# A change to a kernel

A Trainium2 kernel in Tile for eight cores. Each change is traced through the code before it is run; then its result is given, and at the end why.

## The inputs

From the reference program:

~~~python
kernel_name = 'mk_flamingo_gated_d1_seqx_r4_1da69b'
~~~

The reference program's inputs, by name, type and shape, before any split over the cores:

~~~text
x: bfloat16 [4, 512, 512]
ctx_512: bfloat16 [4, 512, 128]
g_xattn: bfloat16 [1]
g_ffn: bfloat16 [1]
L0_xattn_W_k: bfloat16 [128, 128]
L0_xattn_b_k: bfloat16 [128]
L0_xattn_ln_gamma: bfloat16 [512]
L0_xattn_ln_beta: bfloat16 [512]
L0_ffn_gate_w: bfloat16 [512, 7]
L0_ffn_expert_bias: bfloat16 [7]
L0_ffn_shared_w1: bfloat16 [1, 512, 512]
L0_ffn_shared_w2: bfloat16 [1, 256, 512]
L0_ffn_routed_w1: bfloat16 [7, 512, 512]
L0_ffn_routed_w2: bfloat16 [7, 256, 512]
~~~

## The kernel

This version passes the check below.

~~~python
import concourse.bass as bass
import concourse.tile as tile
from concourse import mybir
from concourse.libnrt import PhysicalAddress, get_dma_mask_from_physical, logical_to_physical_core_id
F32 = mybir.dt.float32
BF16 = mybir.dt.bfloat16
ACT = mybir.ActivationFunctionType
ALU = mybir.AluOpType
AX = mybir.AxisListType
EN = mybir.EngineType
PSUM = bass.MemoryType.PSUM
GROUPS = [list(range(8))]
D = 512
C = 128
E = 8
CAP = 292
NT = 16
ROUNDS = 6
def input_shard_spec():
    return {
        "x": (("core_a", "core_b"), "hbm", None),
        "ctx_512": (("core_a", "core_b"), None, None),
    }
def kernel(tc, ins, outs):
    nc = tc.nc
    x_d = ins["x"]
    ctx_d = ins["ctx_512"]
    out = outs[0]
    with (
        tc.tile_pool(name="const", bufs=1) as cp,
        tc.tile_pool(name="big", bufs=1) as bp,
        tc.tile_pool(name="work", bufs=2) as wp,
    ):
        ctx_s = cp.tile([128, 4, C], BF16, name="ctx_s")
        wk_s = cp.tile([128, C], BF16, name="wk_s")
        x_s = cp.tile([128, 2, D], BF16, name="x_s")
        gam = cp.tile([128, D], BF16, name="gam")
        beta = cp.tile([128, D], BF16, name="beta")
        g12 = cp.tile([128, 2], BF16, name="g12")
        gw = cp.tile([128, 4, 7], BF16, name="gw")
        ebias = cp.tile([128, 7], BF16, name="ebias")
        w1_tiles = {(a, b): bp.tile([128, b - a, 4, D], BF16, name=f"w1_{a}")
                    for a, b in ((7, 8), (0, 1), (1, 2), (2, 3), (3, 4), (4, 5), (5, 7))}
        w1 = {e: w[:, e - a, :, :] for (a, b), w in w1_tiles.items() for e in range(a, b)}
        order = [7, 0, 1, 2, 3, 4, 5, 6]
        w2_tiles = {(a, b): bp.tile([128, 2 * (b - a), D], BF16, name=f"w2_{a}")
                    for a, b in ((7, 8), (0, 2), (2, 7))}
        w2 = {e: w[:, 2 * (e - a):2 * (e - a) + 2, :] for (a, b), w in w2_tiles.items() for e in range(a, b)}
        def load_w2(engine, a, b):
            src = ins["L0_ffn_shared_w2"][:] if a == 7 else ins["L0_ffn_routed_w2"][a:b]
            engine.dma_start(out=w2_tiles[a, b][:], in_=src.rearrange("e (k p) f -> p (e k) f", p=128))
        with tc.manual_schedule(engines={EN.SP, EN.Activation}):
            nc.scalar.dma_start(out=wk_s[:], in_=ins["L0_xattn_W_k"][:, :])
            nc.sync.dma_start(out=ctx_s[:], in_=ctx_d[0].rearrange("(p c) f -> p c f", c=4))
            nc.sync.dma_start(out=x_s[:], in_=x_d[0].rearrange("(p t) f -> p t f", t=2))
            nc.sync.dma_start(out=g12[:, 0:1], in_=ins["g_xattn"][:].partition_broadcast(128))
            nc.sync.dma_start(out=gam[:], in_=ins["L0_xattn_ln_gamma"][:].partition_broadcast(128))
            nc.sync.dma_start(out=beta[:], in_=ins["L0_xattn_ln_beta"][:].partition_broadcast(128))
            nc.sync.dma_start(out=gw[:], in_=ins["L0_ffn_gate_w"][:, :].rearrange("(p c) e -> p c e", c=4))
            nc.sync.dma_start(out=g12[:, 1:2], in_=ins["g_ffn"][:].partition_broadcast(128))
            nc.sync.dma_start(out=ebias[:], in_=ins["L0_ffn_expert_bias"][:].partition_broadcast(128))
            for (a, b), w in w1_tiles.items():
                src = ins["L0_ffn_shared_w1"][:] if a == 7 else ins["L0_ffn_routed_w1"][a:b]
                nc.sync.dma_start(out=w[:], in_=src.rearrange("e (p c) f -> p e c f", c=4))
            load_w2(nc.sync, 7, 8)
        ident = cp.tile([128, 128], BF16, name="ident")
        identf = cp.tile([128, 128], F32, name="identf")
        sel = cp.tile([128, 2, 128], BF16, name="sel")
        lane = cp.tile([128, NT], BF16, name="lane")
        grid = cp.tile([128, NT], F32, name="grid")
        step1 = cp.tile([128, 1], F32, name="step1")
        junk3 = cp.tile([128, NT], F32, name="junk3")
        score = cp.tile([128, 2, 8], F32, name="score")
        lg = cp.tile([128, 2, 8], F32, name="lg")
        ones = cp.tile([128, 128], BF16, name="ones")
        lo = cp.tile([128, 1], F32, name="lo")
        acc = cp.tile([128, 1], F32, name="acc")
        steps = cp.tile([128, ROUNDS], F32, name="steps")
        negm = cp.tile([128, 1], BF16, name="negm")
        w8 = cp.tile([128, 256], BF16, name="w8")
        dum = cp.tile([128, D], BF16, name="dum")
        pieces = [(t, a, a + 256) for t in range(2) for a in (0, 256)]
        every = [bp.tile([128, 8, b - a], BF16, name=f"every{i}") for i, (t, a, b) in enumerate(pieces)]
        groups = [[(0, 4), (4, 8)], [(0, 4), (4, 8)], [(0, 4), (4, 6), (6, 8)], [(0, 3), (3, 6), (6, 8)]]
        arrivals = sum(len(g) for g in groups)
        sc = cp.tile([128, 256], F32, name="sc")
        t8 = cp.tile([8, 1], F32, name="t8")
        with tc.manual_schedule(engines={EN.Pool, EN.DVE, EN.Activation}):
            nc.vector.memset(dum[:], 0.0)
            nc.scalar.preload_act_table_set("natural_log_exp_and_others")
            nc.gpsimd.memset(ident[:], 0.0)
            nc.gpsimd.affine_select(out=ident[:], in_=ident[:], compare_op=ALU.not_equal, fill=1.0,
                                    base=0, pattern=[[-1, 128]], channel_multiplier=1)
            nc.gpsimd.iota(grid[:], pattern=[[1, NT]], base=1, channel_multiplier=0,
                           allow_small_or_imprecise_dtypes=True)
            nc.vector.memset(ones[:], 1.0)
            nc.vector.memset(negm[:], -1.0 / D)
            nc.vector.memset(score[:], 0.0)
            nc.vector.memset(lg[:], -3.0e38)
            nc.vector.memset(lo[:], 0.0)
            nc.vector.memset(acc[:], 0.0)
            for n in range(ROUNDS):
                nc.gpsimd.memset(steps[:, n:n + 1], 1.0 / 16 ** (n + 1))
            nc.gpsimd.tensor_copy(identf[:], ident[:])
            nc.gpsimd.tensor_copy(sel[:], ident[:, 0:2].unsqueeze(2).to_broadcast([128, 2, 128]))
            nc.gpsimd.memset(w8[:], 0.0)
        x1 = cp.tile([128, 2, D], F32, name="x1")
        xhT = cp.tile([128, 4, 256], BF16, name="xhT")
        s8 = cp.tile([8, 256], F32, name="s8")
        kv = cp.tile([128, 4, C], BF16, name="kv")
        kvgT = cp.tile([128, D], BF16, name="kvgT")
        Cm = cp.tile([128, C], BF16, name="Cm")
        xT = cp.tile([128, 4, 256], BF16, name="xT")
        oT = cp.tile([128, 256], BF16, name="oT")
        ctxT = cp.tile([128, 4, 128], BF16, name="ctxT")
        ctxg = cp.tile([128, D], BF16, name="ctxg")
        wkT = cp.tile([128, C], BF16, name="wkT")
        negmean = cp.tile([128, 1], F32, name="negmean")
        th = cp.tile([128, 2], F32, name="th")
        st = cp.tile([128, 4, 6], F32, name="st")
        mv = cp.tile([128, 2, 2], F32, name="mv")
        epsv = cp.tile([128, 2], F32, name="epsv")
        mu = cp.tile([128, 2], F32, name="mu")
        nmu = cp.tile([128, 2], F32, name="nmu")
        tq = cp.tile([128, 1], F32, name="tq")
        s0 = cp.tile([128, 2], F32, name="s0")
        xm = cp.tile([128, 2, D], BF16, name="xm")
        base = cp.tile([128, 2, 7], F32, name="base")
        csum = cp.tile([128, 7], F32, name="csum")
        prod = cp.tile([128, 256], BF16, name="prod")
        vv = cp.tile([128, 2], F32, name="vv")
        r = cp.tile([128, 2], F32, name="r")
        rinv = cp.tile([128, 2], F32, name="rinv")
        diag = cp.tile([128, 2, 128], BF16, name="diag")
        eT = cp.tile([128, 4, 256], BF16, name="eT")
        ex = cp.tile([128, 2, D], BF16, name="ex")
        junk = cp.tile([128, 2, D], BF16, name="junk")
        junk2 = cp.tile([128, D], BF16, name="junk2")
        mx = cp.tile([128, 2], F32, name="mx")
        nb = cp.tile([128, 2], F32, name="nb")
        sm = cp.tile([128, 2], F32, name="sm")
        cf = cp.tile([128, 2], F32, name="cf")
        s1 = cp.tile([128, 2], F32, name="s1")
        s2 = cp.tile([128, 2], F32, name="s2")
        vr = cp.tile([128, 2], F32, name="vr")
        rs = cp.tile([128, 2], F32, name="rs")
        lnv = cp.tile([128, 2], F32, name="lnv")
        tmp = cp.tile([128, 2, 7], F32, name="tmp")
        top = cp.tile([128, 2, 8], F32, name="top")
        af = cp.tile([128, 2, 7], F32, name="af")
        nxt = cp.tile([128, 1], F32, name="nxt")
        dg = cp.tile([128, 2, 128], BF16, name="dg")
        dgc = cp.tile([128, 2, 128], BF16, name="dgc")
        rsb = cp.tile([128, 256], BF16, name="rsb")
        xuT = cp.tile([128, 4, 256], BF16, name="xuT")
        cmp = cp.tile([128, 256], BF16, name="cmp")
        cnt = cp.tile([128, 1], BF16, name="cnt")
        ge = cp.tile([128, NT], F32, name="ge")
        wb = cp.tile([128, 8, 256], BF16, name="wb")
        hT = [bp.tile([128, 2, 256], BF16, name=f"hT_{e}") for e in range(E)]
        with (
            tc.tile_pool(name="ps", bufs=1, space=PSUM) as ps,
            tc.collective(replica_groups=GROUPS, shared_outs=[sc[:], t8[:], *(ev[:, 1:8, :] for ev in every)],
                          sems=3 + arrivals) as cc,
        ):
            def bank(shape, dtype, name, tag, bufs=1):
                return ps.tile(shape, dtype, name=name, tag=tag, bufs=bufs)
            def hbank(shape, dtype, name):
                return bank(shape, dtype, name, "h", 4)
            def keep_warm(n):
                ps_d = bank([128, D], F32, "ps_d", "d")
                for _ in range(n):
                    nc.tensor.matmul(ps_d[:], dum[:, 0:128], dum[:], start=True, stop=True)
            with tc.manual_schedule(engines={EN.PE, EN.DVE, EN.Activation, EN.Pool, EN.SP}):
                keep_warm(5)
                with nc.allow_low_precision("zeros and ones"):
                    nc.vector.tensor_reduce(lane[:], ident[:].rearrange("p (g j) -> p j g", j=NT), axis=AX.X, op=ALU.add)
                nc.vector.scalar_tensor_tensor(junk3[:], lane[:], 1.0, grid[:], op0=ALU.mult, op1=ALU.mult, accum_out=step1[:])
                ps_wk = bank([128, 128], BF16, "ps_wk", "s")
                ps_ct = [hbank([128, 2, 128], BF16, f"ps_ct{j}") for j in range(2)]
                ps_m = bank([128, 1], F32, "ps_m", "c")
                for c in range(4):
                    nc.tensor.matmul(ps_m[:], ctx_s[:, c, :], negm[:], start=(c == 0), stop=(c == 3))
                for c in range(4):
                    nc.tensor.transpose(ps_ct[c // 2][:, c % 2, :], ctx_s[:, c, :], ident[:])
                nc.tensor.transpose(ps_wk[:], wk_s[:], ident[:])
                nc.vector.tensor_copy(negmean[:], ps_m[:])
                nc.vector.tensor_scalar(ctxT[:, 0:2, :], ps_ct[0][:], negmean[:], None, op0=ALU.add)
                nc.scalar.copy(wkT[:], ps_wk[:])
                nc.scalar.activation(ctxT[:, 2:4, :], ps_ct[1][:], ACT.Identity, bias=negmean[:])
                nc.gpsimd.tensor_tensor(ctxg[:].rearrange("k (p c) -> k c p", c=4), ctxT[:],
                                        gam[:].rearrange("k (p c) -> k c p", c=4), op=ALU.mult)
                ps_xTa = hbank([128, 2, 2, 128], BF16, "ps_xTa")
                ps_xTb = bank([128, 1, 2, 128], BF16, "ps_xTb", "s")
                ps_xTc = bank([128, 1, 2, 128], BF16, "ps_xTc", "d")
                ps_kva = hbank([128, 2, C], F32, "ps_kva")
                ps_kvb = hbank([128, 2, C], F32, "ps_kvb")
                def x_up(c):
                    for t in range(2):
                        nc.tensor.transpose((ps_xTa, ps_xTa, ps_xTb, ps_xTc)[c][:, c % 2 if c < 2 else 0, t, :], x_s[:, t, c::4], ident[:])
                def stats(j):
                    nc.vector.bn_stats(st[:, j, :], x_s[:, j // 2, (j % 2) * 256:(j % 2 + 1) * 256])
                x_up(0)
                x_up(1)
                for c in range(4):
                    nc.tensor.matmul((ps_kva, ps_kvb)[c // 2][:, c % 2, :], ctxT[:, c, :], wkT[:], start=True, stop=True)
                x_up(2)
                x_up(3)
                stats(0)
                nc.vector.tensor_copy(xT[:, 0:2, :], ps_xTa[:].rearrange("p c t i -> p c (t i)"))
                nc.scalar.copy(kv[:, 0:2, :], ps_kva[:])
                nc.scalar.copy(kv[:, 2:4, :], ps_kvb[:])
                nc.scalar.copy(xT[:, 2:3, :], ps_xTb[:].rearrange("p c t i -> p c (t i)"))
                stats(1)
                stats(2)
                nc.vector.tensor_copy(xT[:, 3:4, :], ps_xTc[:].rearrange("p c t i -> p c (t i)"))
                stats(3)
                nc.scalar.activation(th[:], g12[:], ACT.Exp, scale=2.0)
                ps_C = bank([128, C], F32, "ps_C", "c")
                ps_kvT = hbank([128, D], F32, "ps_kvT")
                ps_o = [bank([128, 128], F32, "ps_o0", "o"), hbank([128, 128], F32, "ps_o1")]
                for c in range(4):
                    nc.tensor.matmul(ps_C[:], kv[:, c, :], kv[:, c, :], start=(c == 0), stop=(c == 3))
                for c in range(4):
                    for t in range(2):
                        nc.tensor.matmul(ps_o[t][:], kv[:, c, :], xT[:, c, t * 128:(t + 1) * 128], start=(c == 0), stop=(c == 3))
                nc.tensor.matmul(ps_kvT[:], wkT[:], ctxg[:], start=True, stop=True)
                nc.scalar.mul(Cm[:], ps_C[:], 1.0 / D)
                nc.vector.tensor_scalar(th[:], th[:], 1.0, None, op0=ALU.add)
                nc.vector.tensor_copy(oT[:, 0:128], ps_o[0][:])
                nc.scalar.copy(oT[:, 128:256], ps_o[1][:])
                nc.scalar.copy(kvgT[:], ps_kvT[:])
                ps_Co = bank([128, 256], F32, "ps_Co", "o")
                ps_xg = bank([128, 3, 8], F32, "ps_xg", "s")
                ps_V = [bank([128, 1], F32, "ps_V", "c")[:], ps_xg[:, 2, 7:8]]
                nc.tensor.matmul(ps_Co[:], Cm[:], oT[:], start=True, stop=True)
                keep_warm(1)
                nc.vector.reciprocal(th[:], th[:])
                for t in range(2):
                    nc.vector.bn_aggr(mv[:, t, :], st[:, 2 * t:2 * t + 2, :].rearrange("p a b -> p (a b)"))
                for t in range(2):
                    sl = slice(t * 128, (t + 1) * 128)
                    nc.vector.tensor_tensor(prod[:, sl], ps_Co[:, sl], oT[:, sl], op=ALU.mult)
                    nc.tensor.matmul(ps_V[t], prod[:, sl], ones[:, 0:1], start=True, stop=True)
                    if t == 0:
                        nc.vector.tensor_scalar(epsv[:], mv[:, :, 1], 1e-5, 1e-6 * D, op0=ALU.add, op1=ALU.mult)
                def log_v(t):
                    nc.scalar.activation(vv[:, t:t + 1], ps_V[t], ACT.Ln, bias=epsv[:, t:t + 1])
                def exp_v(dst, t, sign):
                    nc.scalar.activation(dst[:, t:t + 1], vv[:, t:t + 1], ACT.Exp, scale=0.5 * sign)
                log_v(0)
                exp_v(rinv, 0, 1)
                log_v(1)
                exp_v(r, 0, -1)
                exp_v(rinv, 1, 1)
                exp_v(r, 1, -1)
                nc.vector.tensor_scalar(th[:], th[:], -2.0, 1.0, op0=ALU.mult, op1=ALU.add)
                nc.vector.scalar_tensor_tensor(mu[:], th[:, 0:1].to_broadcast([128, 2]), 1.0 / D, mv[:, :, 0],
                                               op0=ALU.mult, op1=ALU.add)
                nc.vector.tensor_scalar(nmu[:], mu[:], -1.0, None, op0=ALU.mult)
                ps_t = [hbank([128, D], F32, f"ps_t{t}") for t in range(2)]
                for t in range(2):
                    nc.tensor.matmul(ps_t[t][:], oT[:, t * 128:(t + 1) * 128], kvgT[:], start=True, stop=False)
                for t in range(2):
                    nc.vector.tensor_scalar(diag[:, t, :], ident[:], rinv[:, t:t + 1], None, op0=ALU.mult)
                for t in range(2):
                    nc.scalar.activation(xm[:, t, :], x_s[:, t, :], ACT.Identity, bias=nmu[:, t:t + 1])
                nc.gpsimd.tensor_scalar(tq[:], th[:, 0:1], th[:, 0:1], 1.0 / (D * D), op0=ALU.mult, op1=ALU.mult)
                nc.gpsimd.tensor_scalar(s0[:], mv[:, :, 1], tq[:], 1e-5, op0=ALU.add, op1=ALU.add)
                for t in range(2):
                    nc.tensor.matmul(ps_t[t][:], diag[:, t, :], beta[:], start=False, stop=True)
                for t in range(2):
                    for c in range(4):
                        nc.tensor.matmul(ps_xg[:, t, 0:7], xT[:, c, t * 128:(t + 1) * 128], gw[:, c, :],
                                         start=(c == 0), stop=(c == 3))
                for c in range(4):
                    nc.tensor.matmul(ps_xg[:, 2, 0:7], ones[:], gw[:, c, :], start=(c == 0), stop=(c == 3))
                keep_warm(4)
                for t in range(2):
                    nc.vector.tensor_reduce(mx[:, t:t + 1], ps_t[t][:], axis=AX.X, op=ALU.max)
                    nc.vector.scalar_tensor_tensor(nb[:, t:t + 1], mx[:, t:t + 1], -1.0, r[:, t:t + 1],
                                                   op0=ALU.mult, op1=ALU.mult)
                nc.vector.tensor_copy(csum[:], ps_xg[:, 2, 0:7])
                for t in range(2):
                    nc.vector.scalar_tensor_tensor(base[:, t, :], csum[:], nmu[:, t:t + 1], ps_xg[:, t, 0:7],
                                                   op0=ALU.mult, op1=ALU.add)
                ps_e = bank([128, 2, 4, 128], BF16, "ps_e", "o")
                ps_g = bank([128, 2, 8], F32, "ps_g", "c")
                ps_s = bank([8, 256], F32, "ps_s", "s")
                ps_h = [[hbank([128, 2, 128], F32, f"ps_h{t}{j}") for j in range(2)] for t in range(2)]
                def part_x(t, j):
                    for c in range(2):
                        nc.tensor.matmul(ps_h[t][j][:, c, :], xm[:, t, 2 * j + c::4], ident[:], start=(c == 0), stop=False)
                def part_e(t):
                    for j in range(2):
                        for c in range(2):
                            nc.tensor.matmul(ps_h[t][j][:, c, :], ex[:, t, 2 * j + c::4], dgc[:, t, :],
                                             start=False, stop=(c == 1))
                def exp_up(t):
                    for c in range(4):
                        nc.tensor.transpose(ps_e[:, t, c, :], ex[:, t, c::4], ident[:])
                def put(engine, t, j):
                    dst = xuT[:, 2 * j:2 * j + 2, t * 128:(t + 1) * 128]
                    if engine is nc.scalar:
                        engine.copy(dst, ps_h[t][j][:])
                    else:
                        engine.tensor_copy(dst, ps_h[t][j][:])
                part_x(0, 0)
                part_x(0, 1)
                for t in range(2):
                    nc.scalar.activation(ex[:, t, :], ps_t[t][:], ACT.Exp, bias=nb[:, t:t + 1], scale=r[:, t:t + 1],
                                         accum_out=sm[:, t:t + 1])
                    if t == 0:
                        exp_up(0)
                        part_x(1, 0)
                    else:
                        part_x(1, 1)
                    nc.vector.reciprocal(cf[:, t:t + 1], sm[:, t:t + 1])
                    nc.vector.tensor_scalar(dgc[:, t, :], ident[:], cf[:, t:t + 1], th[:, 0:1], op0=ALU.mult, op1=ALU.mult)
                    nc.vector.tensor_tensor(cf[:, t:t + 1], cf[:, t:t + 1], th[:, 0:1], op=ALU.mult)
                    if t == 0:
                        part_e(0)
                for c in (0, 1):
                    nc.scalar.copy(xuT[:, c, 0:128], ps_h[0][0][:, c, :])
                put(nc.scalar, 0, 1)
                def square(t):
                    nc.scalar.activation(junk[:, t, :], ex[:, t, :], ACT.Square, scale=D ** -0.5, accum_out=s2[:, t:t + 1])
                def cross(t):
                    nc.vector.scalar_tensor_tensor(junk2[:], ex[:, t, :], 2.0 / D, xm[:, t, :],
                                                   op0=ALU.mult, op1=ALU.mult, accum_out=s1[:, t:t + 1])
                square(0)
                cross(0)
                ph = [bank([128, 2, 256], F32, f"ph0{half}", "ds"[half]) for half in range(2)]
                for c in range(4):
                    if c == 1:
                        part_e(1)
                        put(nc.vector, 1, 0)
                        put(nc.scalar, 1, 1)
                    for half in range(2):
                        for f in range(2):
                            col = (2 * (1 - half) + f) * 128
                            nc.tensor.matmul(ph[half][:, f, 0:128], w1[7][:, c, col:col + 128], xuT[:, c, 0:128],
                                             start=(c == 0 and f == 0), stop=(c == 3 and f == 1))
                exp_up(1)
                square(1)
                cross(1)
                nc.gpsimd.tensor_scalar(vr[:, 0:1], s2[:, 0:1], cf[:, 0:1], s1[:, 0:1], op0=ALU.mult, op1=ALU.add)
                nc.gpsimd.tensor_scalar(vr[:, 0:1], vr[:, 0:1], cf[:, 0:1], s0[:, 0:1], op0=ALU.mult, op1=ALU.add)
                nc.vector.scalar_tensor_tensor(vr[:, 1:2], s2[:, 1:2], cf[:, 1:2], s1[:, 1:2], op0=ALU.mult, op1=ALU.add)
                nc.vector.scalar_tensor_tensor(vr[:, 1:2], vr[:, 1:2], cf[:, 1:2], s0[:, 1:2], op0=ALU.mult, op1=ALU.add)
                nc.scalar.copy(eT[:, :, 0:128], ps_e[:, 0])
                nc.scalar.activation(lnv[:], vr[:], ACT.Ln)
                nc.scalar.activation(rs[:], lnv[:], ACT.Exp, scale=-0.5)
                nc.vector.tensor_copy(eT[:, :, 128:256], ps_e[:, 1])
                for t in range(2):
                    nc.gpsimd.tensor_scalar(x1[:, t, :], ex[:, t, :], cf[:, t:t + 1], None, op0=ALU.mult)
                    nc.gpsimd.tensor_tensor(x1[:, t, :], x1[:, t, :], x_s[:, t, :], op=ALU.add)
                def gates(t):
                    for c in range(4):
                        nc.tensor.matmul(ps_g[:, t, 0:7], eT[:, c, t * 128:(t + 1) * 128], gw[:, c, :],
                                         start=(c == 0), stop=(c == 3))
                for t in range(2):
                    nc.vector.tensor_scalar(dg[:, t, :], ident[:], rs[:, t:t + 1], None, op0=ALU.mult)
                ps_r = {}
                def norm(t):
                    if t == 0:
                        ps_r[0] = bank([128, 256], F32, "ps_r", "d")
                    nc.tensor.matmul(ps_r[0][:, t * 128:(t + 1) * 128], ones[:], dg[:, t, :], start=True, stop=True)
                def logits():
                    nc.scalar.copy(rsb[:], ps_r[0][:])
                    for t in range(2):
                        nc.vector.scalar_tensor_tensor(tmp[:, t, :], ps_g[:, t, 0:7], cf[:, t:t + 1], base[:, t, :],
                                                       op0=ALU.mult, op1=ALU.add)
                    for t in range(2):
                        nc.vector.scalar_tensor_tensor(lg[:, t, 0:7], tmp[:, t, :], rs[:, t:t + 1], ebias[:],
                                                       op0=ALU.mult, op1=ALU.add)
                    nc.scalar.activation(af[:], lg[:, :, 0:7], ACT.Exp, scale=-1.0)
                    for t in range(2):
                        nc.vector.max(top[:, t, :], lg[:, t, :])
                    for a, b in ((0, 1), (1, 2), (2, 4)):
                        nc.vector.tensor_tensor(xhT[:, a:b, :], xuT[:, a:b, :],
                                                rsb[:].unsqueeze(1).to_broadcast([128, b - a, 256]), op=ALU.mult)
                        if a == 1:
                            nc.vector.tensor_scalar(af[:], af[:], 1.0, None, op0=ALU.add)
                    nc.vector.reciprocal(af[:], af[:])
                    for t in range(2):
                        nc.vector.scalar_tensor_tensor(score[:, t, 0:7], lg[:, t, 0:7], top[:, t, 1:2], af[:, t, :],
                                                       op0=ALU.is_ge, op1=ALU.mult)
                def count_above():
                    with nc.allow_low_precision("counts to 256 are exact in bf16"):
                        nc.vector.scalar_tensor_tensor(cmp[:], sc[:], acc[:], nxt[:].to_broadcast([128, 256]),
                                                       op0=ALU.subtract, op1=ALU.is_ge, accum_out=cnt[:])
                def gate_copy(q):
                    pc[q] = wp.tile([128, 2, 256], BF16, name="pc", bufs=8)
                    nc.scalar.copy(pc[q][:], up[q][:])
                def gate_up(q):
                    nc.vector.tensor_tensor(hT[order[q]][:], pc[q][:], sg[q][:], op=ALU.mult)
                def weigh(e, t):
                    sl = slice(t * 128, (t + 1) * 128)
                    nc.vector.tensor_tensor(hT[e][:, :, sl], hT[e][:, :, sl],
                                            wb[:, e:e + 1, sl].to_broadcast([128, 2, 128]), op=ALU.mult)
                def spread():
                    ps_w = bank([128, 2, 256], F32, "ps_w", "s")
                    for i in range(2):
                        nc.tensor.matmul(ps_w[:, i, :], sel[:, i, :], w8[:], start=True, stop=True)
                    nc.scalar.copy(wb[:, 0:2, :], ps_w[:])
                def spread_by_dma(engine, e):
                    engine.dma_start(out=wb[:, e, :], in_=w8[e:e + 1, :].unsqueeze(1).to_broadcast([1, 128, 256]))
                RAW = 2
                GATE = [18, 21]
                NORM = [25, 26]
                LOGITS = 27
                TABLE = 29
                SEND = 39
                RAWS = 40
                FIRST = 41
                COUNT = [57, 65, 73, 81, 89, 97]
                WEIGHT = 104
                SPREAD = 116
                sg, pc, up = {}, {}, {}
                for k in range(16 * E):
                    q, i = divmod(k, 16)
                    e, half = order[q], i // 8
                    if k in GATE:
                        gates(GATE.index(k))
                    if k in NORM:
                        norm(NORM.index(k))
                    if k == LOGITS:
                        logits()
                        nc.scalar.copy(sg[1][:], ph[0][:])
                        gate_copy(0)
                    if k == TABLE:
                        nc.scalar.preload_act_table(ACT.Silu)
                    if k == RAWS:
                        nc.vector.tensor_scalar(nxt[:], step1[:], 1.0 / 16, None, op0=ALU.mult)
                        for x in range(RAW):
                            nc.vector.tensor_tensor(sg[x][:], sg[x][:], rsb[:].unsqueeze(1).to_broadcast([128, 2, 256]),
                                                    op=ALU.mult)
                            nc.scalar.activation(sg[x][:], sg[x][:], ACT.Silu)
                            nc.gpsimd.tensor_tensor(pc[x][:], pc[x][:], rsb[:].unsqueeze(1).to_broadcast([128, 2, 256]),
                                                    op=ALU.mult)
                    if k == SEND:
                        for t in range(2):
                            nc.tensor.transpose(ps_s[:, t * 128:(t + 1) * 128], score[:, t, :], identf[:])
                        nc.vector.tensor_copy(s8[:], ps_s[:])
                        inc = cc.remote_dma_broadcast_einops(
                            sc[:], s8[:].unsqueeze(1).to_broadcast([8, 16, 256]), remote_sem=cc.sems[0],
                            rearrange="R S q k -> S (R q) k")
                        cc.wait_inc(cc.sems[0], inc, acquire=[sc[:]])
                        nc.gpsimd.memset(w2_tiles[0, 2][:, 0, 0:1], 0.0)
                        load_w2(nc.sync, 0, 2)
                        load_w2(nc.sync, 2, 7)
                    if k == FIRST:
                        count_above()
                    if k in COUNT:
                        n = COUNT.index(k)
                        ps_c = bank([128, NT], F32, "ps_c", "c")
                        nc.tensor.matmul(ps_c[:], cnt[:].to_broadcast([128, 128]), lane[:], start=True, stop=True)
                        nc.vector.scalar_tensor_tensor(ge[:], ps_c[:], float(CAP), steps[:, n:n + 1].to_broadcast([128, NT]),
                                                       op0=ALU.is_ge, op1=ALU.mult, accum_out=acc[:])
                        if n < ROUNDS - 1:
                            if n == 0:
                                nc.vector.tensor_scalar(nxt[:], step1[:], 1.0 / 256, None, op0=ALU.mult)
                            count_above()
                        nc.vector.tensor_tensor(lo[:], lo[:], acc[:], op=ALU.add)
                        if n < ROUNDS - 2:
                            nc.vector.scalar_tensor_tensor(nxt[:], step1[:], 1.0 / 16 ** (n + 3), lo[:],
                                                           op0=ALU.mult, op1=ALU.add)
                        if n == ROUNDS - 1:
                            inc = cc.remote_dma_broadcast_einops(
                                t8[:], lo[0:1, :], remote_sem=cc.sems[1], repeat="R p f -> S (R p) f")
                            cc.wait_inc(cc.sems[1], inc, acquire=[t8[:]])
                            for x in range(4):
                                gate_up(x)
                    if k == WEIGHT + 2:
                        gate_up(4)
                        gate_up(5)
                    if k == WEIGHT:
                        nc.vector.scalar_tensor_tensor(w8[0:8, :], s8[:], t8[:], s8[:], op0=ALU.is_ge, op1=ALU.mult)
                        for x, engine in ((2, nc.sync), (6, nc.gpsimd), (3, nc.sync), (5, nc.gpsimd), (4, nc.sync)):
                            spread_by_dma(engine, x)
                    if k == SPREAD:
                        spread()
                    if i % 8 == 0 and q > 0:
                        ph[half] = hbank([128, 2, 256], F32, "ph")
                    src = xuT if q < RAW else xhT
                    sl = slice(0 if q else 128, 256)
                    f, c = divmod(i % 8, 4)
                    col = (2 * (1 - half) + f) * 128
                    nc.tensor.matmul(ph[half][:, f, sl], w1[e][:, c, col:col + 128], src[:, c, sl],
                                     start=(c == 0), stop=(c == 3))
                    if i == 7:
                        sg[q] = wp.tile([128, 2, 256], BF16, name="sg", bufs=8)
                        if q == 0:
                            nc.scalar.copy(sg[q][:], ph[0][:])
                        elif q >= RAW:
                            nc.scalar.activation(sg[q][:], ph[0][:], ACT.Silu)
                    if i == 15:
                        if q == E - 1:
                            break
                        up[q] = ph[1]
                        if q > 0:
                            gate_copy(q)
                gate_up(E - 2)
                def weigh_last(t):
                    sl = slice(t * 128, (t + 1) * 128)
                    nc.vector.tensor_tensor(hT[6][:, :, sl], ph[1][:, :, sl], sg[7][:, :, sl], op=ALU.mult)
                late = (7, 0, 1, 2, 6, 5, 3, 4)
                ps_out = {}
                def add(i, n):
                    t, a, b = pieces[i]
                    if n == 0:
                        ps_out[i] = bank([128, b - a], F32, f"ps_out{i}", "od"[i]) if i < 2 else hbank([128, b - a], F32, f"ps_out{i}")
                    for k in range(2):
                        nc.tensor.matmul(ps_out[i][:], hT[late[n]][:, k, t * 128:(t + 1) * 128], w2[late[n]][:, k, a:b],
                                         start=(n == 0 and k == 0), stop=(n == 7 and k == 1))
                def finish(i):
                    t, a, b = pieces[i]
                    nc.vector.scalar_tensor_tensor(every[i][:, 0, :], ps_out[i][:], th[:, 1:2], x1[:, t, a:b],
                                                   op0=ALU.mult, op1=ALU.add)
                for e in range(3):
                    weigh(e, 0)
                nc.vector.tensor_tensor(sg[7][:], sg[7][:], wb[:, 6:7, :].to_broadcast([128, 2, 256]), op=ALU.mult)
                weigh_last(0)
                for e in (5, 3, 4):
                    weigh(e, 0)
                for n in range(8):
                    add(0, n)
                    if n == 3:
                        add(1, 0)
                finish(0)
                for e in range(6):
                    weigh(e, 1)
                weigh_last(1)
                for i in range(1, len(pieces)):
                    for n in range(i == 1, 8):
                        add(i, n)
                    finish(i)
            o_v = out[:, :, :].rearrange("b (h p t) f -> t p (b h) f", h=2, t=2)
            sent = cc.sems[2 + arrivals]
            for arm in tc.SwitchCoreId([EN.Pool, EN.SP], n=256):
                rank = arm.logical % 8
                first = arm.logical - rank
                phys = [logical_to_physical_core_id(first + q, arm.node_id_4, trn_type="TRN2") for q in range(8)]
                masks = [get_dma_mask_from_physical(q, phys[0]) for q in phys]
                count = [bin(m).count("1") for m in masks]
                pa = PhysicalAddress.from_phys(phys[0])
                got = iter(cc.sems[2:2 + arrivals])
                for i, (t, a, b) in enumerate(pieces):
                    for lo_r, hi_r in groups[i]:
                        sem = next(got)
                        senders = range(max(lo_r, 1), hi_r)
                        if rank in senders:
                            cc.remote_dma(every[i][:, rank, :], every[i][:, 0, :], remote_sem=sem, local_sem=sent,
                                          pid=pa.pnc, routing_id=pa.rid, dma_engine_mask=masks[rank])
                        if not rank:
                            cc.wait_inc(sem, sum(count[q] for q in senders),
                                        acquire=[every[i][:, senders[0]:hi_r, :]])
                            nc.sync.dma_start(out=o_v[t][:, lo_r:hi_r, a:b], in_=every[i][:, lo_r:hi_r, :])
                if rank:
                    cc.wait_inc(sent, len(pieces) * count[rank],
                                acquire_for_writing=[ev[:, 0, :] for ev in every], block_collective=True)
~~~

## The check

Each version is built for the chip and then run in the instruction-level simulator with its race detector on. The run must end, and the outputs must be finite and agree with the reference within bounds. A version can fail by a data race, a semaphore race, a deadlock, NaN or inf, wrong values, a read of memory that it has not written, or a refusal by the build. The simulator fills memory that was never written with NaN and refuses most reads of bytes that still belong to an earlier tile. Tile gives a tile its slot at its first write; tiles of one tag take their slots in the order in which the code first writes them, while other ready work may be reordered; a deadlock over slots is found when the kernel is built.

## Change 1, to the kernel above

~~~diff
--- before.py
+++ after.py
@@ -126,7 +126,7 @@
         s0 = cp.tile([128, 2], F32, name="s0")
         xm = cp.tile([128, 2, D], BF16, name="xm")
         base = cp.tile([128, 2, 7], F32, name="base")
-        csum = cp.tile([128, 7], F32, name="csum")
+        xg = cp.tile([128, 3, 8], F32, name="xg")
         prod = cp.tile([128, 256], BF16, name="prod")
         vv = cp.tile([128, 2], F32, name="vv")
         r = cp.tile([128, 2], F32, name="r")
@@ -280,10 +280,6 @@
                     nc.vector.tensor_reduce(mx[:, t:t + 1], ps_t[t][:], axis=AX.X, op=ALU.max)
                     nc.vector.scalar_tensor_tensor(nb[:, t:t + 1], mx[:, t:t + 1], -1.0, r[:, t:t + 1],
                                                    op0=ALU.mult, op1=ALU.mult)
-                nc.vector.tensor_copy(csum[:], ps_xg[:, 2, 0:7])
-                for t in range(2):
-                    nc.vector.scalar_tensor_tensor(base[:, t, :], csum[:], nmu[:, t:t + 1], ps_xg[:, t, 0:7],
-                                                   op0=ALU.mult, op1=ALU.add)
                 ps_e = bank([128, 2, 4, 128], BF16, "ps_e", "o")
                 ps_g = bank([128, 2, 8], F32, "ps_g", "c")
                 ps_s = bank([8, 256], F32, "ps_s", "s")
@@ -311,6 +307,7 @@
                     nc.scalar.activation(ex[:, t, :], ps_t[t][:], ACT.Exp, bias=nb[:, t:t + 1], scale=r[:, t:t + 1],
                                          accum_out=sm[:, t:t + 1])
                     if t == 0:
+                        nc.scalar.copy(xg[:, :, 0:7], ps_xg[:, :, 0:7])
                         exp_up(0)
                         part_x(1, 0)
                     else:
@@ -361,6 +358,9 @@
                                          start=(c == 0), stop=(c == 3))
                 for t in range(2):
                     nc.vector.tensor_scalar(dg[:, t, :], ident[:], rs[:, t:t + 1], None, op0=ALU.mult)
+                for t in range(2):
+                    nc.vector.scalar_tensor_tensor(base[:, t, :], xg[:, 2, 0:7], nmu[:, t:t + 1], xg[:, t, 0:7],
+                                                   op0=ALU.mult, op1=ALU.add)
                 ps_r = {}
                 def norm(t):
                     if t == 0:
@@ -407,16 +407,16 @@
                 def spread_by_dma(engine, e):
                     engine.dma_start(out=wb[:, e, :], in_=w8[e:e + 1, :].unsqueeze(1).to_broadcast([1, 128, 256]))
                 RAW = 2
-                GATE = [18, 21]
-                NORM = [25, 26]
-                LOGITS = 27
-                TABLE = 29
-                SEND = 39
-                RAWS = 40
-                FIRST = 41
-                COUNT = [57, 65, 73, 81, 89, 97]
-                WEIGHT = 104
-                SPREAD = 116
+                GATE = [16, 18]
+                NORM = [20, 21]
+                LOGITS = 22
+                TABLE = 25
+                SEND = 37
+                RAWS = 38
+                FIRST = 39
+                COUNT = [55, 63, 71, 79, 87, 95]
+                WEIGHT = 102
+                SPREAD = 114
                 sg, pc, up = {}, {}, {}
                 for k in range(16 * E):
                     q, i = divmod(k, 16)
@@ -427,7 +427,6 @@
                         norm(NORM.index(k))
                     if k == LOGITS:
                         logits()
-                        nc.scalar.copy(sg[1][:], ph[0][:])
                         gate_copy(0)
                     if k == TABLE:
                         nc.scalar.preload_act_table(ACT.Silu)
@@ -491,9 +490,9 @@
                                      start=(c == 0), stop=(c == 3))
                     if i == 7:
                         sg[q] = wp.tile([128, 2, 256], BF16, name="sg", bufs=8)
-                        if q == 0:
+                        if q < RAW:
                             nc.scalar.copy(sg[q][:], ph[0][:])
-                        elif q >= RAW:
+                        else:
                             nc.scalar.activation(sg[q][:], ph[0][:], ACT.Silu)
                     if i == 15:
                         if q == E - 1:
~~~

### Trace

1. Hunks in order.
   - (a) `csum` [128,7] F32 becomes `xg` [128,3,8] F32 in pool `const`.
   - (b) The DVE copy of `csum` and the two `base` operations are removed from the place after `nb`.
   - (c) `nc.scalar.copy(xg[:, :, 0:7], ps_xg[:, :, 0:7])` is added on ACT inside `if t == 0`, after the first `Exp`. It reads the PSUM bank of tag "s".
   - (d) The two `base` operations return on DVE after `dg`, reading `xg`.
   - (e) The schedule constants move 2 to 5 trips earlier.
   - (f) The `sg[1]` copy leaves `LOGITS`.
   - (g) At `i == 7` the raw copy now covers `q < RAW`, and the other trips take Silu.

2. Hunk (a), names and space. No printed line still reads `csum`. A partition of `xg` holds 3*8*4 = 96 bytes against 28, so growth is tens of bytes and no sum is needed.

3. Hunk (c), who writes the bytes? `ps_xg[:, t, 0:7]` comes from four matmuls for each t, and `ps_xg[:, 2, 0:7]` from the four with `ones`. All are issued on PE before `keep_warm(4)`, so the 21 columns copied are complete. Column 7 holds only `ps_V[1]` in row 2. It is outside 0:7, so neither the copy nor `base` touches unwritten PSUM or SBUF. Shapes agree as [128,3,7] on both sides. ScalarE may read PSUM and write SBUF, and F32 is kept. The Trainium skill lists copy as filler in every table set, so the neighbouring Exp needs no other set.

4. Does the later read of `ps_xg` collide with the next owner of tag "s"? First writes of that tag run `ps_wk`, `ps_xTb`, `ps_xg`, `ph0[1]`, `ps_s`, `ps_w`. `ps_s` is named earlier but first written at `SEND`. `ph0[1]` is first written in the `for c in range(4)` block, after the added copy in code order. Its slot therefore waits on the copy. The copy waits on PE matmuls issued earlier and sits behind `Exp` of t=0, which needs `ps_t[0]`, `nb` and `r`. None of these depends on `ph0[1]`, so there is no cycle. The skill warns about a bank collision between engines, but the accessors of this tile and the release before the next tile are tracked by Tile.

5. Neighbours on ACT: `Exp` t=0, copy, `Exp` t=1. PE goes on with `exp_up(0)` and `part_x(1, 0)`. `part_x(1, 0)` writes a "h" slot which one of `ps_kva`, `ps_kvb`, `ps_kvT`, `ps_o1` or `ps_t` held earlier. Does the copy stand before a release that the copy itself needs? No, because the `ps_xg` matmuls precede all of these PE instructions.

6. Hunk (b), waits that left with the block. DVE no longer reads `ps_xg`, so the release of its bank depends on the ACT accessors (`log_v(1)` and the copy). `ps_g` on tag "c" follows `ps_V`, whose reader is `log_v(0)`, and the removed block has no part in that.

7. Hunk (d). The operands are `xg[:, 2, 0:7]`, the scalar `nmu[:, t:t+1]` and `xg[:, t, 0:7]`. Both tensors are in SBUF from partition 0, so the quadrant condition for two SBUF inputs is not met. `base` is [128,7] for each t. Its first reader is `logits()` (`tmp`), issued later on DVE. The cross-engine read of `xg` waits on the ACT copy, and that copy precedes on ACT the `rs` that `dg` needs. The value is csum*nmu + xg as before, in F32.

8. Hunk (e), first trips. k=7 copies `sg[0]` from `ph0[0]`.
   - k=16: `gates(0)` reads `eT[:, :, 0:128]`, then `ph[0]` of q=1 takes a "h" slot freed by `put` or the two xuT copies.
   - k=18: `gates(1)` reads the half from the DVE copy, issued before the loop.
   - k=20: `ps_r` takes tag "d" from `ph0[0]`, whose last reader is the k=7 copy. Could that copy wait on something after k=20? ACT before it needs `vr`, `ps_e` and `ps_h`, all fed by code before the loop. It closes.
   - k=21: the second half of `ps_r` is written.
   - k=22: `logits()` finds both halves of `ps_r` and `ps_g`, then `gate_copy(0)` reads `up[0]`, set at k=15.

9. Hunks (f) and (g). `sg[1]` is created at k=23, after `LOGITS` = 22. Would a leftover use at 22 meet a missing key? The line is removed there, and k=23 copies `ph[0]`, which is q=1's half 0 written in k=16..23. For q=2, k=39 takes Silu. The raw treatment at `RAWS` covers x in 0,1, so each raw gate gets `rsb` and Silu exactly once.

10. The table: `TABLE` = 25 comes after the last Exp (`af`, k=22). Only copies lie between it and the Silu operations at k=38 and 39. No later Exp or Ln exists in the loop.

11. `SEND` = 37 transposes `score`, computed at 22. `ps_s` takes tag "s" from `ph0[1]`, released by `gate_copy(0)` at 22. `RAWS` = 38 reads `pc[0]` from k=22, `pc[1]` from k=31, `sg[0]` and `sg[1]`, and sets `nxt`. `FIRST` = 39 uses `nxt` after that. The order SEND, RAWS, FIRST is the old one shifted by two. Does DVE waiting for `sc` at 39 hold a slot that the send needs? ACT drains "h" banks by Silu and `gate_copy`. The DVE multiplies that feed ACT's Silu are issued before `count_above()`. No cycle.

12. xhT: first needed at k=32 (q=2), written in `logits()` at 22. Trips 16..31 use `xuT`. Good.

13. Middle and late trips. `COUNT` = 55, 63, 71, 79, 87, 95: n is 0..5, and `ps_c` (tag "c") follows `ps_g`, read at 22. At k=95 `gate_up(0..3)` needs `pc[3]`, made at k=63, and `sg[3]` from k=55. `WEIGHT` = 102 reads `t8` after its `wait_inc`, and `s8`. At 104, `gate_up(4)` and `gate_up(5)` need `pc[5]`, made at k=95 after that trip's matmul. It holds: the `i == 15` code of 95 precedes 104. `SPREAD` = 114 reads `w8` written at 102, and `ps_w` follows `ps_s`. The eight `sg` and at most eight `pc` tiles fit `bufs=8`.

14. Semaphores: `cc.sems[0]` and `cc.sems[1]` are used once each in unchanged order, and the tail arms are untouched.

15. Weighing: no fault was found. The riskiest new access is the ACT read of `ps_xg`, whose bank passes to `ph0[1]`. It closes because the first write of `ph[1]` stands after the copy in the code, and the copy depends only on earlier PE work. The next risk is the early `LOGITS`, closed by `if q < RAW:` at k=23 and by `up[0]` at k=15. The forecast is a pass.

Verdict before the run: it passes the check (chance of passing: 90 in 100).

### Result

The version passed the check.

## Why change 1 passed

A near version deadlocked:

~~~text
concourse.bass_interp.DeadlockException: Deadlock detected!
Tile ph01_425 (needed by I-428, InstMatmult from kernel.py::338) is waiting for a slot of tag 's' of pool 'ps' (bufs=1); all of that tag's slots are held by ps_xg_333.
If the tiles on a line above must be live at the same time, raise bufs= for their tag or give some of them another tag.
Core 0, ins I-429, InstMatmult from kernel.py::338 deadlocked waiting for instruction I-428, InstMatmult from kernel.py::338 to start in instruction I-429
Core 0, ins I-430, InstMatmult from kernel.py::293 deadlocked waiting for instruction I-429, InstMatmult from kernel.py::338 to start in instruction I-430
[cut]
~~~

From that version to this one:

~~~diff
--- before.py
+++ after.py
@@ -127,5 +127,5 @@
         xm = cp.tile([128, 2, D], BF16, name="xm")
         base = cp.tile([128, 2, 7], F32, name="base")
-        csum = cp.tile([128, 7], F32, name="csum")
+        xg = cp.tile([128, 3, 8], F32, name="xg")
         prod = cp.tile([128, 256], BF16, name="prod")
         vv = cp.tile([128, 2], F32, name="vv")
@@ -308,4 +308,5 @@
                                          accum_out=sm[:, t:t + 1])
                     if t == 0:
+                        nc.scalar.copy(xg[:, :, 0:7], ps_xg[:, :, 0:7])
                         exp_up(0)
                         part_x(1, 0)
@@ -358,7 +359,6 @@
                 for t in range(2):
                     nc.vector.tensor_scalar(dg[:, t, :], ident[:], rs[:, t:t + 1], None, op0=ALU.mult)
-                nc.vector.tensor_copy(csum[:], ps_xg[:, 2, 0:7])
-                for t in range(2):
-                    nc.vector.scalar_tensor_tensor(base[:, t, :], csum[:], nmu[:, t:t + 1], ps_xg[:, t, 0:7],
+                for t in range(2):
+                    nc.vector.scalar_tensor_tensor(base[:, t, :], xg[:, 2, 0:7], nmu[:, t:t + 1], xg[:, t, 0:7],
                                                    op0=ALU.mult, op1=ALU.add)
                 ps_r = {}
~~~

Tag "s" has one slot (`bufs=1`). `ps_xg` holds it until its last reader finishes; `ph0[1]` wants it next. That rule comes from the code and the message.

The near version read `ps_xg` in `nc.vector.tensor_copy(csum[:], ps_xg[:, 2, 0:7])` and in the `base` operations after `dg`. On DVE these stand behind `put(nc.vector, 1, 0)`, which needs `part_e(1)`. On PE, `part_e(1)` is issued in the `c == 1` trip, behind the first matmuls into `ph0[1]`, and those wait for the slot. The cycle is closed. The message names `ph01_425` waiting for tag 's' held by `ps_xg_333`; I-428 and I-429 are the matmuls of `kernel.py::338`, and I-430, behind them, is likely the first of `part_e(1)`.

Here `nc.scalar.copy(xg[:, :, 0:7], ps_xg[:, :, 0:7])` is the last reader. It follows the first `Exp` on ACT and needs only PE work issued before the `ph0` matmuls, so the bank is released in time. The late `base` operations read SBUF. In the kernel before the change, the `csum` copy and `base` stood ahead of `put(nc.vector, 1, 0)` in DVE order, and before those matmuls in the code, which gave the same protection.

The earlier constants hold too: `sg[1]` is filled at k=23, `up[0]` is set at k=15, and `LOGITS` is 22.

On a chip. No chip run of this version is shown, and a pass in the simulator leaves that open.

The trace in hindsight. The forecast was right. Step 4 decided it: it lists the owners of tag "s", puts `ph0[1]` after `ps_xg`, and shows that the added ACT copy depends only on earlier PE work. Steps 6 and 7 support it, since DVE no longer reads `ps_xg` and the moved `base` reads `xg`. Steps 8 to 13 settle the moved constants: k=23, k=15 and k=22 recount correctly, as do k=39, k=63 and k=95. The result settles the slot questions of steps 4, 5, 8 and 11 for this build.

To carry over. When reads of a PSUM tile move later in a manual schedule, check that its last reader does not wait, through any engine's order, on PE work queued behind the first write of the next tile of a tag with one slot. A copy to SBUF placed before that write breaks the cycle, provided its own inputs come from earlier work.
